# Final per-node message sum moved from fp32 matmuls to bf16 one-hots with messages split in three bf16 parts

A Trainium2 kernel in raw Bass, reviewed for correctness before it was run.

## The reference

~~~python
import numpy as np
import jax
import jax.numpy as jnp
def _softmax(x, axis=-1):
    return jax.nn.softmax(x, axis=axis)
def _gelu(x):
    return jax.nn.gelu(x, approximate=True)
def _silu(x):
    return jax.nn.silu(x)
def _sigmoid(x):
    return jax.nn.sigmoid(x)
def _layernorm(x, axis=-1, eps=1e-05):
    m = jnp.mean(x, axis=axis, keepdims=True)
    v = jnp.var(x, axis=axis, keepdims=True)
    return (x - m) / jnp.sqrt(v + eps)
def _scatter_add(tgt, idx, src, axis=0):
    return tgt.at[idx].add(src)
def _segment_sum(src, seg, n):
    return jax.ops.segment_sum(src, seg, n)
kernel_name = 'mk_gnn_preln_d2_gnn_r8_a7d9f8'
def setup_inputs(seed: int=0):
    np.random.seed(seed)
    _w = jnp.asarray
    def _rec_inputs():
        import jax
        import jax.numpy as jnp
        _gk = jax.random.key(seed)
        x = -0.0005121 + 1.001 * jax.random.normal(jax.random.fold_in(_gk, 1), (12500, 32), jnp.float32)
        src = jax.random.randint(jax.random.fold_in(_gk, 2), (400000,), 0, 12500, jnp.int32)
        dst = jnp.minimum((12500 * jax.random.uniform(jax.random.fold_in(_gk, 3), (400000,)) ** 2.0).astype(jnp.int32), 99999)
        _o = jnp.argsort(dst, stable=True)
        src = src[_o]
        dst = dst[_o]
        edge_attr_16 = -3.57403e-05 + 0.999761 * jax.random.normal(jax.random.fold_in(_gk, 11), (400000, 16), jnp.float32)
        edge_weight = jax.random.uniform(jax.random.fold_in(_gk, 14), (400000,), jnp.float32, 0.0, 0.999999)
        return (x, src, dst, edge_attr_16, edge_weight)
    x, src, dst, edge_attr_16, edge_weight = _rec_inputs()
    def _L0_gnn_setup():
        import jax, jax.numpy as jnp
        import numpy as np
        N_ATOMS = 12500
        N_EDGES = 37500
        ATOM_DIM = 32
        BOND_DIM = 16
        STEPS = 4
        def _gru_cell(x, h, W_ih, W_hh, b_ih, b_hh):
            gi = x @ W_ih.T + b_ih
            gh = h @ W_hh.T + b_hh
            i_r, i_z, i_n = jnp.split(gi, 3, axis=-1)
            h_r, h_z, h_n = jnp.split(gh, 3, axis=-1)
            r = jax.nn.sigmoid(i_r + h_r)
            z = jax.nn.sigmoid(i_z + h_z)
            n = jnp.tanh(i_n + r * h_n)
            return (1.0 - z) * n + z * h
        key = jax.random.key(seed)
        ks = jax.random.split(key, 8)
        atom_features = jax.random.normal(ks[0], (N_ATOMS, ATOM_DIM), dtype=jnp.float32)
        bond_features = jax.random.normal(ks[1], (N_EDGES, BOND_DIM), dtype=jnp.float32)
        pair_indices = jax.random.randint(ks[2], (N_EDGES, 2), 0, N_ATOMS, dtype=jnp.int64 if jax.config.jax_enable_x64 else jnp.int32)
        W_bond = jax.random.normal(ks[3], (BOND_DIM, ATOM_DIM * ATOM_DIM), dtype=jnp.float32) * 0.05
        b_bond = jnp.zeros((ATOM_DIM * ATOM_DIM,), dtype=jnp.float32)
        W_ih = jax.random.normal(ks[4], (3 * ATOM_DIM, ATOM_DIM), dtype=jnp.float32) * 0.1
        W_hh = jax.random.normal(ks[5], (3 * ATOM_DIM, ATOM_DIM), dtype=jnp.float32) * 0.1
        b_ih = jnp.zeros((3 * ATOM_DIM,), dtype=jnp.float32)
        b_hh = jnp.zeros((3 * ATOM_DIM,), dtype=jnp.float32)
        return {'atom_features': atom_features, 'bond_features': bond_features, 'pair_indices': pair_indices, 'W_bond': W_bond, 'b_bond': b_bond, 'W_ih': W_ih, 'W_hh': W_hh, 'b_ih': b_ih, 'b_hh': b_hh}
    _L0_gnn_all = _L0_gnn_setup()
    _L0_gnn_in = {k: v for k, v in _L0_gnn_all.items() if k in ('W_bond', 'b_bond', 'W_ih', 'W_hh', 'b_ih', 'b_hh')}
    del _L0_gnn_all
    def _L1_gnn_setup():
        import jax, jax.numpy as jnp
        import numpy as np
        N_NODES = 12500
        N_EDGES = 200000
        D_FEAT = 32
        key = jax.random.key(seed)
        k1, k2, k3 = jax.random.split(key, 3)
        x = jax.random.normal(k1, (N_NODES, D_FEAT), dtype=jnp.float32)
        edge_index = jax.random.randint(k2, (2, N_EDGES), 0, N_NODES, dtype=jnp.int64)
        edge_weight = jax.random.uniform(k3, (N_EDGES,), dtype=jnp.float32)
        return {'x': x, 'edge_index': edge_index, 'edge_weight': edge_weight}
    _L1_gnn_all = _L1_gnn_setup()
    _L1_gnn_in = {k: v for k, v in _L1_gnn_all.items() if k in ()}
    del _L1_gnn_all
    return {'x': x, 'src': src, 'dst': dst, 'edge_attr_16': edge_attr_16, 'edge_weight': edge_weight, 'L0_gnn_W_bond': _L0_gnn_in['W_bond'], 'L0_gnn_b_bond': _L0_gnn_in['b_bond'], 'L0_gnn_W_ih': _L0_gnn_in['W_ih'], 'L0_gnn_W_hh': _L0_gnn_in['W_hh'], 'L0_gnn_b_ih': _L0_gnn_in['b_ih'], 'L0_gnn_b_hh': _L0_gnn_in['b_hh']}
def reference(x, src, dst, edge_attr_16, edge_weight, L0_gnn_W_bond, L0_gnn_b_bond, L0_gnn_W_ih, L0_gnn_W_hh, L0_gnn_b_ih, L0_gnn_b_hh):
    import jax
    import jax.numpy as jnp
    def _L0_gnn_ref(atom_features, bond_features, pair_indices, W_bond, b_bond, W_ih, W_hh, b_ih, b_hh):
        import jax, jax.numpy as jnp
        import numpy as np
        N_ATOMS = 12500
        N_EDGES = 37500
        ATOM_DIM = 32
        BOND_DIM = 16
        STEPS = 4
        def _gru_cell(x, h, W_ih, W_hh, b_ih, b_hh):
            gi = x @ W_ih.T + b_ih
            gh = h @ W_hh.T + b_hh
            i_r, i_z, i_n = jnp.split(gi, 3, axis=-1)
            h_r, h_z, h_n = jnp.split(gh, 3, axis=-1)
            r = jax.nn.sigmoid(i_r + h_r)
            z = jax.nn.sigmoid(i_z + h_z)
            n = jnp.tanh(i_n + r * h_n)
            return (1.0 - z) * n + z * h
        n_atoms, d = atom_features.shape
        edge_mats = (bond_features @ W_bond + b_bond).reshape(-1, d, d)
        dst = pair_indices[:, 0]
        nbr = pair_indices[:, 1]
        h = atom_features
        for _ in range(STEPS):
            msg = jnp.einsum('eij,ej->ei', edge_mats, h[nbr])
            agg = jax.ops.segment_sum(msg, dst, num_segments=n_atoms)
            h = _gru_cell(agg, h, W_ih, W_hh, b_ih, b_hh)
        return h
    def _L1_gnn_ref(x, edge_index, edge_weight):
        import jax, jax.numpy as jnp
        import numpy as np
        N_NODES = 12500
        N_EDGES = 200000
        D_FEAT = 32
        num_nodes = x.shape[0]
        row, col = (edge_index[0], edge_index[1])
        deg = jax.ops.segment_sum(jnp.ones_like(edge_weight), col, num_segments=num_nodes)
        deg_inv_sqrt = jnp.where(deg > 0, jax.lax.rsqrt(deg), 0.0)
        norm = deg_inv_sqrt[row] * edge_weight * deg_inv_sqrt[col]
        msgs = x[row] * norm[:, None]
        out = jax.ops.segment_sum(msgs, col, num_segments=num_nodes)
        return out
    edge_index = jnp.stack([src, dst])
    edge_index_t = jnp.stack([src, dst], axis=1)
    h = jnp.maximum(_layernorm(x, axis=-1), 0.0)
    x = x + _L0_gnn_ref(h, edge_attr_16, edge_index_t, L0_gnn_W_bond, L0_gnn_b_bond, L0_gnn_W_ih, L0_gnn_W_hh, L0_gnn_b_ih, L0_gnn_b_hh)
    h = jnp.maximum(_layernorm(x, axis=-1), 0.0)
    x = x + _L1_gnn_ref(h, edge_index, edge_weight)
    return x
_drawn_inputs = setup_inputs
def setup_inputs(seed=0):
    import zlib
    import numpy as np
    out = dict(_drawn_inputs(seed))
    spreads = {'L0_gnn_b_bond': (0.0, 0.1), 'L0_gnn_b_ih': (0.0, 0.1), 'L0_gnn_b_hh': (0.0, 0.1)}
    factors = {}
    for name, (base, spread) in spreads.items():
        noise = np.random.default_rng([zlib.crc32(name.encode()), seed]).standard_normal(out[name].shape)
        drawn = base * np.exp(spread * noise) if base else spread * noise
        out[name] = jnp.asarray(drawn.astype(out[name].dtype))
    for name, factor in factors.items():
        out[name] = (out[name] * factor).astype(out[name].dtype)
    return out
~~~

## The kernel before

This version passed the check below.

Parts that the change does not touch are left out, as marked.

~~~python
from contextlib import ExitStack
import concourse.bass as bass
from concourse import mybir
F32 = mybir.dt.float32
BF16 = mybir.dt.bfloat16
I32 = mybir.dt.int32
ALU = mybir.AluOpType
ACT = mybir.ActivationFunctionType
AX = mybir.AxisListType
P = 128
STEPS = 4
CH = 4
NQ = 4
QP = P // NQ
CPT = QP // CH
J1 = 25
JG = 5
J2 = 16
J3 = P // CPT
GI = 4
GB = 7
BIG = 1 << 23
EPS = 1e-5
W_ONE, W_DST, W_WEIGHT, W_POS_D, W_LO_D, W3 = 16, 17, 18, 19, 20, 21
K1 = 17
def up(a, b):
    return -(-a // b) * b
class Chain:
    def __init__(self, engine, sem, base=0):
        self.engine, self.sem, self.base, self.n = engine, sem, base, 0
    def __call__(self, instruction):
        instruction.then_inc(self.sem, 1)
        self.n += 1
        self.engine.wait_ge(self.sem, self.base + self.n)
def pairs(engine, total, body):
    with engine.Fori(0, total // 2) as i:
        body(i * 2, 0, i)
        body(i * 2 + 1, 1, i)
    if total % 2:
        body(total - 1, 0, total // 2)
def pairs_after_first(engine, total, body):
    body(0, 0, 0, True)
    if total > 2:
        with engine.Fori(0, (total - 1) // 2) as i:
            body(i * 2 + 1, 1, i, False)
            body(i * 2 + 2, 0, i + 1, False)
    if total % 2 == 0:
        body(total - 1, 1, total // 2 - 1, False)
def gnn_program(nc, x, src, dst, attr, weight, w_bond, b_bond, w_ih, w_hh, b_ih, b_hh, out):
    N, D = x.shape
    E = src.shape[0]
    KA = attr.shape[1]
    assert D == 32 and KA == 16 and E % (P * J1) == 0
    HB = up(N, P) // P
    HG = up(HB, GB)
    NG = HG // GB
    T1 = E // P
    IT1 = T1 // J1
    T2 = up(T1 + HB, 2 * J2)
    IT2 = T2 // J2
    T3 = up(-(-(E + N * (CH - 1)) // P), 2 * GI * J3)
    IT3 = T3 // J3
    QS = T3 * QP
    QC = QS // CH
    NCH = NQ * QC
    FULL = N // P
    REST = N - FULL * P
    NT = J3 * CPT
    NGR = IT3 // GI
    GW = GI * NT
    assert T3 * P < BIG and T2 * P < BIG and HB <= P and HB * D <= 7 * 512 and NT == P and T2 % 4 == 0
    r3 = nc.dram_tensor("edges_by_node", [T3 * P, W3], F32).ap()
    m2_all = nc.dram_tensor("messages_by_bucket", [T2 * P + GI * P * J3, D + 1], F32).ap()
    m2 = m2_all[0:T2 * P]
    st = nc.dram_tensor("chunk_sums", [NCH, D], F32).ap()
    ht = nc.dram_tensor("h_table", [HG * P, D], F32).ap()
    gx = nc.dram_tensor("g_by_chunk", [NCH, D], F32).ap()
    gs = nc.dram_tensor("g_of_every_chunk", [NCH, D], F32).ap()
    flags = nc.dram_tensor("carry_flags", [NCH, 1], F32).ap()
    outer = ExitStack()
    with outer:
        def sem(name):
            return outer.enter_context(nc.semaphore(name))
        def alloc(stack):
            def sb(name, shape, dt=F32):
                return stack.enter_context(nc.sbuf_tensor(name, shape, dt))
            def pb(name, shape, dt=F32):
                return stack.enter_context(nc.psum_tensor(name, shape, dt))
            return sb, pb
        sb, _ = alloc(outer)
        iota_b = sb("iota_b", [P, P], BF16)
        iota1_b = sb("iota1_b", [P, P], BF16)
        iota1_f = sb("iota1_f", [P, P])
        part_f = sb("part_f", [P, 1])
        ident_f = sb("ident_f", [P, P])
        ident_b = sb("ident_b", [P, P], BF16)
        after_b = sb("after_b", [P, P], BF16)
        rest_b = sb("rest_b", [P, P], BF16)
        before_f = sb("before_f", [P, P])
        before_b = sb("before_b", [P, P], BF16)
        ones_f = sb("ones_f", [P, P])
        minus2 = sb("minus2", [P, 1])
        ones_b = sb("ones_b", [P, P], BF16)
        zrow = sb("zrow", [P, 1])
        pack_d = sb("pack_d", [1, T2 // 4], I32)
        node_s = sb("node_s", [P, P])
# ... lines 107 to 114 left out
        s_seen = sem("waits_seen")
        def hold(engine):
            engine.sem_inc(s_seen, 1)
        def hi_registers(eng, pack, word):
            w = eng.value_load(pack[0:1, bass.ds(word, 1)], min_val=0, max_val=(1 << 28) - 1)
            return [nc.s_assert_within((w // (1 << (7 * k))) % 128, 0, HB - 1,
                                       skip_runtime_bounds_check_because="buckets are numbered below HB")
                    for k in range(4)]
        with ExitStack() as sort:
# ... lines 124 to 129 left out
            def onehots(eng, out, key, width):
                n = out.shape[1]
                return eng.tensor_tensor(out, iota_b[:, 0:width].unsqueeze(1).broadcast_to([P, n, width]),
                                         key.unsqueeze(2).broadcast_to([P, n, width]), ALU.is_equal)
            def of(keys, it):
                return keys[:, bass.ds(it, 1), :].rearrange("p a u -> p (a u)")
            s_keys = sem("keys_loaded")
            s_iota = sem("iotas_made")
# ... lines 138 to 146 left out
            with ExitStack() as c1:
# ... lines 148 to 151 left out
                oh_d = [sb(f"oh_d{b}", [P, J1, P], BF16) for b in range(2)]
                dist = sb("distance", [P, J1, P], BF16)
                key_v = [sb(f"key_v{b}", [P, 3, J1], BF16) for b in range(2)]
                neg = [sb(f"neg_lo_d{b}", [P, J1]) for b in range(2)]
                key_i = sb("key_i", [P, IT1, J1], I32)
                tmp_i = sb("tmp_i", [P, IT1, J1], I32)
                zeros = sb("zeros", [P, 3200])
                one_fill = sb("one_fill", [P, NCH // P])
                iota_f = sb("iota_f", [P, P])
                iota_i = sb("iota_i", [P, P], I32)
                part_i = sb("part_i", [P, 1], I32)
                pnode_s = pb("pnode_s", [P, P])
                pnode_d = pb("pnode_d", [P, P])
                block = c1.enter_context(nc.Block())
                @block.sync
                def _(sp):
                    sp.dma_start(key_i[:], src.rearrange("(i p u) -> p i u", p=P, u=J1)).then_inc(s_keys, 16)
                    sp.wait_ge(s_split, 1)
                    sp.dma_start(key_i[:], dst.rearrange("(i p u) -> p i u", p=P, u=J1)).then_inc(s_keys, 16)
                    sp.wait_ge(s_zero, 1)
                    n = 0
                    for table in (r3, m2, gx):
                        flat = table.rearrange("(p a) w -> p (a w)", p=P)
                        for at in range(0, flat.shape[1], 3200):
                            m = min(3200, flat.shape[1] - at)
                            sp.dma_start(flat[:, at:at + m], zeros[:, 0:m]).then_inc(s_fill, 16)
                            n += 1
                    sp.dma_start(flags.rearrange("(p a) w -> p (a w)", p=P), one_fill[:]).then_inc(s_fill, 16)
                    sp.wait_ge(s_fill, 16 * (n + 1))
                @block.gpsimd
                def _(pool):
                    pool.iota(iota_i[:], [[1, P]], base=0, channel_multiplier=0).then_inc(s_iota, 1)
                    pool.iota(part_i[:], [[1, 1]], base=0, channel_multiplier=1).then_inc(s_iota, 1)
                    pool.memset(zeros[:], 0.0).then_inc(s_iota, 1)
                    pool.memset(one_fill[:], 1.0).then_inc(s_iota, 1)
                    pool.wait_ge(s_iota, 4)
                    pool.sem_inc(s_zero, 1)
                @block.vector
                def _(dve):
                    ch = Chain(dve, s_cv, steps_v[0])
                    dve.wait_ge(s_iota, 2)
                    ch(dve.tensor_copy(iota_f[:], iota_i[:]))
                    ch(dve.tensor_copy(iota_b[:], iota_i[:]))
                    ch(dve.tensor_copy(part_f[:], part_i[:]))
                    ch(dve.tensor_scalar(iota1_f[:], iota_f[:], 1.0, None, ALU.add))
                    ch(dve.tensor_scalar(ident_f[:], iota_f[:], part_f[:, 0:1], None, ALU.is_equal))
                    ch(dve.tensor_copy(ident_b[:], ident_f[:]))
                    ch(dve.tensor_scalar(before_f[:], iota_f[:], part_f[:, 0:1], None, ALU.is_gt))
                    ch(dve.tensor_copy(before_b[:], before_f[:]))
                    ch(dve.tensor_scalar(after_b[:], iota_f[:], part_f[:, 0:1], None, ALU.is_lt))
                    ch(dve.tensor_scalar(rest_b[:], iota_f[:], part_f[:, 0:1], None, ALU.is_le))
                    ch(dve.memset(ones_f[:], 1.0))
                    ch(dve.memset(minus2[:], -2.0))
                    ch(dve.memset(zrow[:], 0.0))
                    ch(dve.memset(oh_s[1][:, 0, :], 0.0))
                    dve.sem_inc(s_const, 1)
                    for keys in (lo_s, hi_s, lo_d, hi_d):
                        ch(dve.memset(keys[:, IT1], 0.0))
                    for n, (hi, lo) in enumerate(((hi_s, lo_s), (hi_d, lo_d))):
                        dve.wait_ge(s_keys, 16 * (n + 1))
                        ch(dve.tensor_scalar(tmp_i[:], key_i[:], 7, None, ALU.logical_shift_right))
                        ch(dve.tensor_copy(hi[:, 0:IT1], tmp_i[:]))
                        ch(dve.tensor_scalar(tmp_i[:], key_i[:], 127, None, ALU.bitwise_and))
                        ch(dve.tensor_copy(lo[:, 0:IT1], tmp_i[:]))
                        dve.sem_inc(s_split, 1)
                    base = steps_v[0] + ch.n
                    def build(it, b, i):
                        dve.wait_ge(s_cnt, it + 1)
                        st_ = Chain(dve, s_cv, it * 3 + base)
                        for k, key in enumerate((lo_s, hi_s, hi_d)):
                            st_(dve.tensor_copy(key_v[b][:, k, :], of(key, it)))
                        onehots(dve, oh_s[b][:], key_v[b][:, 0, :], P)
                        onehots(dve, oh_hs[b][:], key_v[b][:, 1, :], HB)
                        onehots(dve, oh_hd[b][:], key_v[b][:, 2, :], HB).then_inc(s_oh_v, 1)
                    pairs(dve, IT1, build)
                    ch.n += 3 * IT1
                    dve.wait_ge(s_cnt, IT1 + 2)
                    ch(dve.tensor_copy(node_s[:, 0:HB], pnode_s[:, 0:HB]))
                    ch(dve.tensor_copy(node_d[:, 0:HB], pnode_d[:, 0:HB]))
                    steps_v[0] += ch.n
                @block.scalar
                def _(act):
                    act.wait_ge(s_split, 2)
                    def build(it, b, i):
                        act.wait_ge(s_cnt, it + 1)
                        act.mul(neg[b][:], of(lo_d, it), -1.0).then_inc(s_neg, 1)
                        act.wait_ge(s_neg, it + 1)
                        act.wait_ge(s_oh_a, it)
                        for u in range(J1):
                            last = act.activation(dist[:, u, :], iota_b[:], ACT.Abs, bias=neg[b][:, u:u + 1], scale=1.0)
                        last.then_inc(s_dist, 1)
                        act.wait_ge(s_dist, it + 1)
                        act.activation(oh_d[b][:], dist[:], ACT.Relu, bias=ones_f[:, 0:1], scale=-1.0).then_inc(s_oh_a, 1)
                    pairs(act, IT1, build)
                @block.tensor
                def _(pe):
                    pe.wait_ge(s_const, 1)
                    for acc in (pnode_s, pnode_d):
                        clear = pe.matmul(acc[:], oh_s[1][:, 0, :], ident_b[:], start=True, stop=False, skip_group_check=True)
                    clear.then_inc(s_cnt, 2)
                    def count(it, b, i):
                        pe.wait_ge(s_oh_v, it + 1)
                        pe.wait_ge(s_oh_a, it + 1)
                        for u in range(J1):
                            pe.matmul(pnode_s[:, 0:HB], oh_s[b][:, u, :], oh_hs[b][:, u, :], start=False, stop=False, skip_group_check=True)
                            last = pe.matmul(pnode_d[:, 0:HB], oh_d[b][:, u, :], oh_hd[b][:, u, :], start=False, stop=False, skip_group_check=True)
                        last.then_inc(s_cnt, 1)
                    pairs(pe, IT1, count)
            sb, _ = alloc(sort)
# ... lines 261 to 264 left out
            s_pp = sem("sums_in_psum")
            with ExitStack() as c2:
                sb, pb = alloc(c2)
                tile_i = sb("tile_i", [P, T2], I32)
# ... lines 269 to 288 left out
                def _(dve):
# ... lines 290 to 300 left out
                    ch(dve.tensor_tensor_scan(starts[:], one, t1[:], 0.0, ALU.mult, ALU.add))
                    ch(dve.tensor_tensor(starts[:], starts[:], t1[:], ALU.subtract))
                    product("transpose", ps[0:HB, 0:P], starts[:])
                    ch(dve.tensor_copy(tb[0:HB, :], ps[0:HB, 0:1]))
# ... lines 305 to 324 left out
                    ch(dve.tensor_tensor_scan(first[:], one, colsum[:], 0.0, ALU.mult, ALU.add))
                    ch(dve.tensor_tensor(first[:], first[:], colsum[:], ALU.subtract))
                    product(ps[:, 0:HB], before_f[:], nchunk[:])
                    ch(dve.tensor_tensor(first[:], first[:], ps[:, 0:HB], ALU.add))
# ... lines 329 to 347 left out
                def _(pe):
                    for n, job in enumerate(jobs):
# ... lines 350 to 352 left out
                        else:
                            pe.matmul(job[0], job[1], job[2], start=True, stop=True).then_inc(s_pp, 1)
            s_ld = [sem(f"edges_loaded{b}") for b in range(2)]
            s_row = sem("rows_made")
# ... lines 357 to 376 left out
            with ExitStack() as c3:
# ... lines 378 to 408 left out
                LS = QP.bit_length() - 1
                L3 = J3.bit_length() - 1
                L2 = J2.bit_length() - 1
                def ring(b, u):
                    return (b * J1 + u) % 2
                @block.sync
                def _(sp):
                    def load(it, b, i):
                        sp.wait_ge(s_row, it + 1)
                        e = bass.ds(it * (P * J1), P * J1)
                        sp.dma_start(at_[b][:], attr[e, :].rearrange("(p u) k -> p u k", p=P)).then_inc(s_ld[b], 16)
                        sp.dma_start(wt[b][:], weight[e].rearrange("(p u) -> p u", p=P)).then_inc(s_ld[b], 16)
# ... lines 421 to 423 left out
                def _(pe):
                    pe.matmul(nextf[:, 0:HB], ident_f[:], slots[:], start=True, stop=False, skip_group_check=True)
                    pe.matmul(nextb[:, 0:HB], ident_f[:], starts[:], start=True, stop=False, skip_group_check=True).then_inc(s_init, 1)
                    def body(it, b, i):
                        def turn(u):
# ... lines 429 to 434 left out
                            pe.transpose(ptp[k][:, 0, :], o_lo[b][:, u, :], ident_b[:]).then_inc(s_tp, 1)
                        def rest(u):
                            pe.wait_ge(s_bxr, it * J1 + u + 1)
                            pe.matmul(nextb[:, 0:HB], rest_b[:], o_bd[b][:, u, :], start=False, stop=False, skip_group_check=True)
                        turn(0)
                        for u in range(J1):
# ... lines 441 to 445 left out
                            pe.matmul(nextb[:, 0:HB], before_b[:], o_bd[b][:, u, :], start=False, stop=False,
                                      skip_group_check=True).then_inc(s_bx, 1)
                            if u + 1 < J1:
                                turn(u + 1)
                            pe.wait_ge(s_ev, t + 3)
                            pe.matmul(psame[k][:, 0:P], row_of[:, u, :], key_t[b][:], start=True, stop=True).then_inc(s_same, 1)
                            pe.wait_ge(s_nf, t + 1)
                            pe.matmul(nextf[:, 0:HB], o_lo[b][:, u, :], o_hi[b][:, u, :], start=False, stop=False,
                                      skip_group_check=True).then_inc(s_add, 1)
                            pe.matmul(plook[k][:, 0:HB], ot_f[k][:], nfs[k][:], start=True, stop=True).then_inc(s_look, 1)
                        rest(J1 - 1)
                    pe.sem_inc(s_look, 2)
                    pairs(pe, IT1, body)
                @block.scalar
                def _(act):
# ... lines 461 to 475 left out
                    def body(it, b, i):
                        def copy(u):
                            t, k = it * J1 + u, ring(b, u)
                            act.wait_ge(s_tp, t + 1)
                            if u == 0:
                                act.copy(key_t[b][:], ptp[k][0:2 * J1, 1, :])
                            act.copy(ot_f[k][:], ptp[k][:, 0, :]).then_inc(s_ev, 1)
                        copy(0)
                        for u in range(J1):
                            t, k = it * J1 + u, ring(b, u)
                            act.wait_ge(s_add, t)
                            act.copy(nfs[k][:], nextf[:, 0:HB]).then_inc(s_nf, 1)
                            if u + 1 < J1:
                                copy(u + 1)
# ... lines 490 to 503 left out
                def _(dve):
                    KP = 18
                    AHEAD = 3
# ... lines 507 to 528 left out
                    def build(it, b, u):
                        dve.tensor_scalar(o_lo[b][:, u, :], iota_b[:], key_f[b][:, 0, u:u + 1], None, ALU.is_equal)
                        dve.tensor_scalar(o_hi[b][:, u, 0:HB], iota_b[:, 0:HB], key_f[b][:, 1, u:u + 1], None, ALU.is_equal).then_inc(s_ob, 1)
                    def place_r3_a(ch, b):
                        ch(dve.tensor_tensor(slot[:], look[b][:], rep_[b][:], ALU.add))
# ... lines 534 to 601 left out
                def _(pool):
                    for h in range(HB):
                        pool.indirect_dma_start(
                            out=flags, out_offset=bass.IndirectOffsetOnAxis(ap=flag_at[:, h:h + 1], axis=0),
                            in_=zrow[:], in_offset=None, bounds_check=NCH - 1, oob_is_err=False).then_inc(s_flag, 16)
                    def scatter(it, b, i):
                        pool.wait_ge(s_row, it + 3)
# ... lines 609 to 619 left out
        with lay:
# ... lines 621 to 740 left out
            GPB = 2
            NB = J3 // GPB
            RING = 4
            KC = K1 * CPT
            with ExitStack() as c7:
# ... lines 746 to 778 left out
                def _(sp):
                    def step(s):
                        def group(n0, ng, b, i, g, past):
                            for j in range(GI):
                                sp.wait_ge(s_a, n0 + j + 1)
                                sp.wait_ge(s_hb, n0 + j + 1)
                                sp.dma_start(rec[j][:], rows3[bass.ds(g * GI + j, 1)].rearrange("a p w -> (a p) w")).then_inc(s_rec[j], 16)
                            sp.wait_ge(s_scan, ng + 1)
                            sp.dma_start(fl[b][:], flag_rows[bass.ds(g, 1)].rearrange("a q c -> (a q) c")
# ... lines 788 to 801 left out
                def _(pool):
                    def step(s):
# ... lines 804 to 822 left out
                        for g in range(NG):
                            for h in range(g * GB, (g + 1) * GB):
                                pool.indirect_dma_start(
                                    out=sums[:, h, :], out_offset=None, in_=st,
                                    in_offset=bass.IndirectOffsetOnAxis(ap=last_chunk[:, h:h + 1], axis=0)).then_inc(s_g[g], 16)
                    nsteps(pool, step)
                @block.vector
                def _(dve):
                    K = 2 * (NQ - 1) * NG + 3 * NG
# ... lines 832 to 918 left out
                def _(pe):
# ... lines 920 to 922 left out
                    def step(s):
                        def weigh(ng, b, copied, part):
# ... lines 925 to 929 left out
                            if part == GI - 1:
                                last.then_inc(s_msg, 1)
                        def turn_scan(ng, b):
                            pe.wait_ge(s_scan, ng + 3)
                            pe.wait_ge(s_sc, ng + 1)
                            hold(pe)
                            for t in range(GI):
                                last = pe.transpose(px[:, t, :], sc[b][:, t * NT:(t + 1) * NT], ident_f[:])
                            last.then_inc(s_tr, 1)
                        def group(n0, ng, b, i, g_, past):
                            for j in range(GI):
                                pe.wait_ge(s_a, n0 + (j + GI + 1))
                                pe.wait_ge(s_hb, n0 + (j + GI + 1))
                                for g in range(NB):
# ... lines 944 to 948 left out
                                    for u in range(g * GPB, (g + 1) * GPB):
                                        at = (u - g * GPB) * KC
                                        last = pe.matmul(pt[g % RING][:, at:at + KC], hq[j % 2][:, u, :, :].rearrange("p q d -> p (q d)"),
                                                         am[j % 2][:, u, :, :].rearrange("p k c -> p (k c)"), start=True, stop=True)
                                    last.then_inc(s_t, 1)
                        groups_of_step(pe, s, group)
                        turn_scan(s * NGR + NGR - 2, 0)
# ... lines 956 to 958 left out
                        for g in range(NG):
                            pe.wait_ge(s_agg, s * NG + g + 1)
                            pe.wait_ge(s_ct, s * NG + g)
                            for h in range(GB):
                                last = pe.transpose(pt[h // 4][0:2 * D + 2, (h % 4) * P:(h % 4 + 1) * P],
                                                    cat[:, g * GB + h, :], ident_f[:])
                            last.then_inc(s_catt, 1)
                            pe.wait_ge(s_ct, s * NG + g + 1)
                            pe.wait_ge(s_pre, s * NG + g)
                            for h in range(GB):
                                last = pe.matmul(pg[:, h, :], ct[:, h, :], wx[:], start=True, stop=True)
                            last.then_inc(s_gate, 1)
                    nsteps(pe, step)
                @block.scalar
                def _(act):
                    act.sem_inc(s_ts, RING)
                    act.sem_inc(s_sc, 1)
                    def step(s):
                        def store(ng, b, uses, g_):
                            act.wait_ge(s_tr, ng + 3)
                            act.wait_ge(s_st[b], uses * (16 * GI))
                            act.copy(sct[b][:], px[:]).then_inc(s_sc, 1)
                            act.wait_ge(s_sc, ng + 2)
                            for t in range(GI):
                                act.dma_start(st_rows[bass.ds(g_ * GI + t, 1)].rearrange("a c q d -> (a c) q d"),
                                              sct[b][:, t, :].rearrange("c (q d) -> c q d", d=D)).then_inc(s_st[b], 16)
                        def group(n0, ng, b, i, g_, past):
                            act.wait_ge(s_msg, ng + 1)
                            for j in range(GI):
                                for g in range(NB):
# ... lines 989 to 992 left out
                                    at = j * NT + g * w
                                    act.copy(ts[b][:, :, at:at + w].rearrange("p k (u c) -> p u k c", c=CPT),
                                             pt[g % RING][:, 0:GPB * KC].rearrange("p (u k c) -> p u k c", u=GPB, k=K1)
                                             ).then_inc(s_ts, 1)
# ... lines 997 to 999 left out
                        for g in range(NG):
                            act.wait_ge(s_catt, s * NG + g + 1)
                            act.wait_ge(s_gate, s * NG + g)
                            act.copy(ct[:, 0:4, :], pt[0][0:2 * D + 2, :].rearrange("p (h l) -> p h l", l=P))
                            act.copy(ct[:, 4:GB, :], pt[1][0:2 * D + 2, 0:(GB - 4) * P].rearrange("p (h l) -> p h l", l=P)).then_inc(s_ct, 1)
                            act.wait_ge(s_gate, s * NG + g + 1)
                            act.wait_ge(s_new, s * NG + g)
# ... lines 1007 to 1033 left out
            with ExitStack() as c8:
# ... lines 1035 to 1053 left out
                MP = 6
                def message_groups(eng, spread, rows):
                    spread(0, 0, 0)
                    with eng.Fori(0, NGR // 2 - 1) as i:
                        spread(i * 2 + 1, 1, i)
                        rows(i * 2, 0, i)
# ... lines 1060 to 1065 left out
                def _(sp):
# ... lines 1067 to 1071 left out
                    def spread(g, b, i):
                        sp.wait_ge(s_gt, g + 1)
                        for j in range(GI):
                            sp.dma_start(gl[b][:, j, :].rearrange("c (q d) -> c q d", d=D),
                                         gx_rows[bass.ds(g * GI + j, 1)].rearrange("a c q d -> (a c) q d")).then_inc(s_gl[b], 16)
                        sp.wait_ge(s_gsc, g + 1)
                        sp.dma_start(fl[b][:], flag_rows[bass.ds(g, 1)].rearrange("a q c -> (a q) c")
                                     .unsqueeze(1).broadcast_to([NQ, QP, GW])).then_inc(s_fl2[b], 16)
                    def rows(g, b, i):
                        for j in range(GI):
                            sp.wait_ge(s_mm, (g * GI + j) * MP + MP)
                            sp.dma_start(rec[j][:], rows3[bass.ds(g * GI + j, 1)].rearrange("a p w -> (a p) w")).then_inc(s_rl[j], 16)
                            if j == 0:
                                sp.wait_ge(s_gst[b], i * (16 * GI) + 16 * GI)
                            sp.dma_start(ge[j][:].rearrange("p u d -> p (u d)"),
                                         gs_chunks[bass.ds(g * GI + j, 1)].rearrange("a k w -> (a k) w")
                                         .unsqueeze(1).broadcast_to([NQ * CPT, CH, J3 * D])).then_inc(s_ge[j], 16)
                    message_groups(sp, spread, rows)
# ... lines 1090 to 1148 left out
                def _(act):
# ... lines 1150 to 1153 left out
                    def spread(g, b, i):
                        act.wait_ge(s_gtb, g + 3)
                        act.wait_ge(s_gst[b], i * (16 * GI))
                        act.copy(gc[b][:], pgb[:]).then_inc(s_gc, 1)
                        act.wait_ge(s_gc, g + 2)
                        for t in range(GI):
                            act.dma_start(gs_rows[bass.ds(g * GI + t, 1)].rearrange("a k q d -> (a k) q d"),
                                          gc[b][:, t, :].rearrange("c (q d) -> c q d", d=D)).then_inc(s_gst[b], 16)
                    message_groups(act, spread, lambda g, b, i: None)
                    for b in range(2):
                        act.wait_ge(s_gst[b], 16 * GI * (NGR // 2))
                @block.tensor
                def _(pe):
                    pe.wait_ge(s_sv, 1)
                    pe.matmul(pgb[:, 0, 0:1], sv[:].rearrange("p q d -> p (q d)"), ones_f[:, 0:1], start=True, stop=True).then_inc(s_ini, 1)
                    pe.sem_inc(s_gt, 2)
                    pe.sem_inc(s_gtb, 2)
                    def spread(g, b, i):
                        pe.wait_ge(s_gl[b], i * (16 * GI) + 16 * GI)
                        pe.wait_ge(s_gsc, g + 2)
                        hold(pe)
                        for j in range(GI):
                            last = pe.transpose(pgt[:, j * NT:(j + 1) * NT], gl[b][:, j, :], ident_f[:])
                        last.then_inc(s_gt, 1)
                        pe.wait_ge(s_gpm, g + 1)
                        pe.wait_ge(s_gc, g + 1)
                        hold(pe)
                        for j in range(GI):
                            last = pe.transpose(pgb[:, j, :], gpm[:, j, :], ident_f[:])
                        last.then_inc(s_gtb, 1)
                    message_groups(pe, spread, lambda g, b, i: None)
                @block.gpsimd
                def _(pool):
                    pool.wait_ge(s_g7, 1)
                    for h in range(HB):
                        pool.indirect_dma_start(
                            out=gx, out_offset=bass.IndirectOffsetOnAxis(ap=flag_at[:, h:h + 1], axis=0),
                            in_=sums[:, h, :], in_offset=None, bounds_check=NCH - 1, oob_is_err=False).then_inc(s_gs, 16)
                    def rows(g, b, i):
                        for j in range(GI):
                            pool.wait_ge(s_mm, (g * GI + j) * MP + (MP * GI + MP))
                            hold(pool)
                            for u in range(J3):
                                pool.indirect_dma_start(
                                    out=m2_all, out_offset=bass.IndirectOffsetOnAxis(ap=ix[j][:, u:u + 1], axis=0),
                                    in_=ms[j][:, u, :], in_offset=None).then_inc(s_ms[j], 16)
                    message_groups(pool, lambda g, b, i: None, rows)
                    for j in range(GI):
                        pool.wait_ge(s_ms[j], 16 * J3 * NGR)
            s_ldn = [sem(f"messages_loaded{b}") for b in range(2)]
            s_on = sem("onehots_n")
            s_sum = sem("messages_summed")
            s_acc0 = sem("sums_cleared")
            s_z8 = sem("zeros_8")
            s_y = sem("y_made")
            s_out = sem("out_stored")
            rows8 = m2.rearrange("(i p u) w -> i p (u w)", p=P, u=J2)
            with ExitStack() as c9:
                sb, pb = alloc(c9)
                mr = [sb(f"mr{b}", [P, J2, D + 1]) for b in range(2)]
                on = [sb(f"on{b}", [P, J2, P]) for b in range(2)]
                zero = sb("zero8", [P, 512])
                y = sb("y", [P, HB, D])
                acc = pb("node_sums", [P, 7 * 512])
                block = c9.enter_context(nc.Block())
                G = J2 // 4
                @block.sync
                def _(sp):
                    def load(it, b, i):
                        sp.wait_ge(s_sum, it + 1)
                        sp.dma_start(mr[b][:], rows8[bass.ds(it, 1)].rearrange("a p w -> (a p) w")).then_inc(s_ldn[b], 16)
                    pairs(sp, IT2, load)
                    sp.wait_ge(s_y, 1)
                    n = 0
                    if FULL:
                        sp.dma_start(node_rows(out, FULL * P), y[:, 0:FULL, :]).then_inc(s_out, 16)
                        n += 16
                    if REST:
                        sp.dma_start(out[FULL * P:N, :], y[0:REST, FULL, :]).then_inc(s_out, 16)
                        n += 16
                    sp.wait_ge(s_out, n)
                @block.vector
                def _(dve):
                    dve.memset(zero[:], 0.0).then_inc(s_z8, 1)
                    def build(it, b, i):
                        dve.wait_ge(s_ldn[b], i * 16 + 16)
                        dve.wait_ge(s_sum, it + 1)
                        for u in range(J2):
                            last = dve.tensor_scalar(on[b][:, u, :], iota1_f[:], mr[b][:, u, D:D + 1], None, ALU.is_equal)
                        last.then_inc(s_on, 1)
                    pairs(dve, IT2, build)
                    dve.wait_ge(s_sum, IT2 + 2)
                    ch = Chain(dve, s_cv, steps_v[0])
                    ch(dve.tensor_tensor(y[:], acc[:, 0:HB * D].rearrange("p (h d) -> p h d", d=D),
                                         dis[:, 0:HB].unsqueeze(2).broadcast_to([P, HB, D]), ALU.mult))
                    dve.tensor_tensor(y[:], y[:], xs[:, 0:HB, :], ALU.add).then_inc(s_y, 1)
                @block.tensor
                def _(pe):
                    pe.sem_inc(s_sum, 2)
                    pe.wait_ge(s_z8, 1)
                    for k in range(7):
                        pe.matmul(acc[:, 512 * k:512 * k + 512], zero[:, 0:P], zero[:], start=True, stop=False, skip_group_check=True)
                    def body(it, b, i):
                        regs = [hi_registers(pe, pack_d, it * G + g) for g in range(G)]
                        pe.wait_ge(s_on, it + 1)
                        for u in range(J2):
                            last = pe.matmul(acc[:, bass.ds(regs[u // 4][u % 4] * D, D)], on[b][:, u, :], mr[b][:, u, 0:D],
                                             start=False, stop=False, skip_group_check=True)
                        last.then_inc(s_sum, 1)
                    pairs(pe, IT2, body)
_INS = ["x", "src", "dst", "edge_attr_16", "edge_weight", "L0_gnn_W_bond", "L0_gnn_b_bond", "L0_gnn_W_ih",
        "L0_gnn_W_hh", "L0_gnn_b_ih", "L0_gnn_b_hh"]
def kernel(**inputs):
    import numpy as _np
    import concourse.bacc as _bacc
    from concourse import mybir as _mybir
    from concourse.bass_utils import run_bass_kernel_spmd as _run
    nc = _bacc.Bacc("TRN2", target_bir_lowering=False, num_devices=1)
    arrays, args = {}, []
    for name in _INS:
        a = _np.ascontiguousarray(inputs[name])
        arrays[f"in_{name}_dram"] = a
        args.append(nc.dram_tensor(f"in_{name}_dram", a.shape, _mybir.dt.from_np(a.dtype), kind="ExternalInput").ap())
    shape = inputs["x"].shape
    args.append(nc.dram_tensor("out_0_dram", shape, _mybir.dt.float32, kind="ExternalOutput").ap())
    gnn_program(nc, *args)
    r = _run(nc, [arrays], core_ids=[0])
    return r.results[0]["out_0_dram"]
~~~

## The change

The last phase sums messages by node with one-hot matmuls, which used fp32 operands on TensorE. The change makes the one-hots bf16 and splits each fp32 message into three bf16 parts whose sum restores the full mantissa, so three bf16 matmuls replace one fp32 matmul. ScalarE rounds the first and second parts while VectorE computes the remainders and the one-hots. The work is double-buffered over the same two slots as the loads.

~~~diff
--- before.py
+++ after.py
@@ -57,8 +57,9 @@
     T1 = E // P
     IT1 = T1 // J1
     T2 = up(T1 + HB, 2 * J2)
     IT2 = T2 // J2
+    assert IT2 % 2 == 0
     T3 = up(-(-(E + N * (CH - 1)) // P), 2 * GI * J3)
     IT3 = T3 // J3
     QS = T3 * QP
     QC = QS // CH
@@ -193,8 +194,9 @@
                     ch(dve.tensor_copy(iota_f[:], iota_i[:]))
                     ch(dve.tensor_copy(iota_b[:], iota_i[:]))
                     ch(dve.tensor_copy(part_f[:], part_i[:]))
                     ch(dve.tensor_scalar(iota1_f[:], iota_f[:], 1.0, None, ALU.add))
+                    ch(dve.tensor_copy(iota1_b[:], iota1_f[:]))
                     ch(dve.tensor_scalar(ident_f[:], iota_f[:], part_f[:, 0:1], None, ALU.is_equal))
                     ch(dve.tensor_copy(ident_b[:], ident_f[:]))
                     ch(dve.tensor_scalar(before_f[:], iota_f[:], part_f[:, 0:1], None, ALU.is_gt))
                     ch(dve.tensor_copy(before_b[:], before_f[:]))
@@ -1201,8 +1203,12 @@
                     for j in range(GI):
                         pool.wait_ge(s_ms[j], 16 * J3 * NGR)
             s_ldn = [sem(f"messages_loaded{b}") for b in range(2)]
             s_on = sem("onehots_n")
+            s_p1 = sem("first_parts")
+            s_r1 = sem("first_rests")
+            s_p2 = sem("second_parts")
+            s_p3 = sem("third_parts")
             s_sum = sem("messages_summed")
             s_acc0 = sem("sums_cleared")
             s_z8 = sem("zeros_8")
             s_y = sem("y_made")
@@ -1210,9 +1216,11 @@
             rows8 = m2.rearrange("(i p u) w -> i p (u w)", p=P, u=J2)
             with ExitStack() as c9:
                 sb, pb = alloc(c9)
                 mr = [sb(f"mr{b}", [P, J2, D + 1]) for b in range(2)]
-                on = [sb(f"on{b}", [P, J2, P]) for b in range(2)]
+                on = [sb(f"on{b}", [P, J2, P], BF16) for b in range(2)]
+                parts = [sb(f"message_parts{b}", [P, 3, J2, D], BF16) for b in range(2)]
+                rest = [sb(f"message_rest{b}", [P, J2, D]) for b in range(2)]
                 zero = sb("zero8", [P, 512])
                 y = sb("y", [P, HB, D])
                 acc = pb("node_sums", [P, 7 * 512])
                 block = c9.enter_context(nc.Block())
@@ -1236,18 +1244,40 @@
                 def _(dve):
                     dve.memset(zero[:], 0.0).then_inc(s_z8, 1)
                     def build(it, b, i):
                         dve.wait_ge(s_ldn[b], i * 16 + 16)
+                        dve.wait_ge(s_p1, it + 1)
+                        dve.tensor_tensor(rest[b][:], mr[b][:, :, 0:D], parts[b][:, 0], ALU.subtract).then_inc(s_r1, 1)
                         dve.wait_ge(s_sum, it + 1)
                         for u in range(J2):
-                            last = dve.tensor_scalar(on[b][:, u, :], iota1_f[:], mr[b][:, u, D:D + 1], None, ALU.is_equal)
+                            last = dve.tensor_scalar(on[b][:, u, :], iota1_b[:], mr[b][:, u, D:D + 1], None, ALU.is_equal)
                         last.then_inc(s_on, 1)
+                        dve.wait_ge(s_p2, it + 1)
+                        dve.tensor_tensor(parts[b][:, 2], rest[b][:], parts[b][:, 1], ALU.subtract).then_inc(s_p3, 1)
                     pairs(dve, IT2, build)
                     dve.wait_ge(s_sum, IT2 + 2)
                     ch = Chain(dve, s_cv, steps_v[0])
                     ch(dve.tensor_tensor(y[:], acc[:, 0:HB * D].rearrange("p (h d) -> p h d", d=D),
                                          dis[:, 0:HB].unsqueeze(2).broadcast_to([P, HB, D]), ALU.mult))
                     dve.tensor_tensor(y[:], y[:], xs[:, 0:HB, :], ALU.add).then_inc(s_y, 1)
+                @block.scalar
+                def _(act):
+                    def first_part(it, b, i):
+                        act.wait_ge(s_ldn[b], i * 16 + 16)
+                        act.wait_ge(s_sum, it + 1)
+                        act.copy(parts[b][:, 0], mr[b][:, :, 0:D]).then_inc(s_p1, 1)
+                    def second_part(it, b):
+                        act.wait_ge(s_r1, it + 1)
+                        act.copy(parts[b][:, 1], rest[b][:]).then_inc(s_p2, 1)
+                    first_part(0, 0, 0)
+                    with act.Fori(0, IT2 // 2 - 1) as i:
+                        second_part(i * 2, 0)
+                        first_part(i * 2 + 1, 1, i)
+                        second_part(i * 2 + 1, 1)
+                        first_part(i * 2 + 2, 0, i + 1)
+                    second_part(IT2 - 2, 0)
+                    first_part(IT2 - 1, 1, IT2 // 2 - 1)
+                    second_part(IT2 - 1, 1)
                 @block.tensor
                 def _(pe):
                     pe.sem_inc(s_sum, 2)
                     pe.wait_ge(s_z8, 1)
@@ -1255,11 +1285,14 @@
                         pe.matmul(acc[:, 512 * k:512 * k + 512], zero[:, 0:P], zero[:], start=True, stop=False, skip_group_check=True)
                     def body(it, b, i):
                         regs = [hi_registers(pe, pack_d, it * G + g) for g in range(G)]
                         pe.wait_ge(s_on, it + 1)
+                        pe.wait_ge(s_p3, it + 1)
+                        hold(pe)
                         for u in range(J2):
-                            last = pe.matmul(acc[:, bass.ds(regs[u // 4][u % 4] * D, D)], on[b][:, u, :], mr[b][:, u, 0:D],
-                                             start=False, stop=False, skip_group_check=True)
+                            for k in range(3):
+                                last = pe.matmul(acc[:, bass.ds(regs[u // 4][u % 4] * D, D)], on[b][:, u, :], parts[b][:, k, u, :],
+                                                 start=False, stop=False, skip_group_check=True)
                         last.then_inc(s_sum, 1)
                     pairs(pe, IT2, body)
 _INS = ["x", "src", "dst", "edge_attr_16", "edge_weight", "L0_gnn_W_bond", "L0_gnn_b_bond", "L0_gnn_W_ih",
         "L0_gnn_W_hh", "L0_gnn_b_ih", "L0_gnn_b_hh"]
~~~

## The check

The check is the build for the chip, then a run in the instruction-level simulator with its race detector on. The run must end, and the outputs must be finite and agree with the reference within bounds. The ways it can end:

A. it passes
B. a data race: two accesses to the same memory (SBUF, PSUM or DRAM) that nothing orders, a PSUM bank conflict among them
C. a semaphore race: a wait that different increments can meet, or an increment or clear that is not ordered with a wait and can change what the wait sees
D. deadlock or hang: instructions wait on each other for ever, whether the build finds the cycle, the simulator stops, or the run times out
E. NaN or inf turns up in an output or on the way
F. wrong values: finite, but they differ from the reference by more than the check allows
G. a read of memory that was never written or still holds another tile's data, or an access out of bounds
H. the build refuses the kernel: no space, an operand or instruction that the hardware rules do not allow, or a check of the builder such as low-precision accumulation
I. the chip stops the program with an error

## The review, before the run

**Counts.** T1 = 3125, HB = 98, T2 = up(3223, 32) = 3232 and IT2 = 202. The new `assert IT2 % 2 == 0` holds. ScalarE runs `first_part(0)`, then 100 trips of second(2i), first(2i+1), second(2i+1), first(2i+2). The tail is second(200), first(201), second(201). Each part therefore runs once per `it`, in order. `s_p1`, `s_p2`, `s_r1` and `s_p3` each have one incrementing engine, rise by one per trip, and are waited at `it + 1`. `s_ldn[0]` in `first_part(i * 2 + 2, 0, i + 1)` is waited at 16(i+1)+16, which is right for the third and later loads.

**`mr[b]`.** ScalarE and VectorE read it; TensorE no longer does. The load of `it` waits `s_sum >= it + 1`. With the initial 2, that means body `it-2` has ended. That body waited `s_on` and `s_p3`, and `s_p3` follows `s_p2`, `s_r1` and `s_p1`. All readers are done before the reload.

**`parts[b]`.**
- Part 0 is written after ScalarE's own `act.wait_ge(s_sum, it + 1)`.
- Part 1 comes later on the same engine, so that wait covers it too.
- Part 2 is written after VectorE's `s_sum` wait.
- TensorE reads all three after `pe.wait_ge(s_p3, it + 1)`, which carries `s_p1` and `s_p2` through VectorE.

**`rest[b]`.** This is the place that deserves the least trust, because VectorE writes it before its own `dve.wait_ge(s_sum, it + 1)`. Its readers at `it-2` are ScalarE's second copy and VectorE's second subtraction. VectorE already waited for the copy through `s_p2`. The subtraction incremented `s_p3`, which body `it-2` awaited. That body raised `s_sum`, which gates the load whose `s_ldn[b]` VectorE waits on before the write. The order is transitive and complete. The same-engine read after write of `rest[b]` is also closed: VectorE's `s_p2` wait follows a ScalarE copy that waited on `s_r1`.

**`on[b]`.** It is written after `s_sum` and read after `s_on`, as before.

**Deadlock.** Second(it) needs only VectorE's first subtraction, which needs first(it). First(it) needs load `it` and body `it-2`. Body `it-2` needs build `it-2`, whose last need is second(it-2), already issued. There is no cycle, and the first two loads start on the initial 2.

**Constants.** `iota1_b` lies in the outer stack and is filled from `iota1_f` in the first block by a chained step. Chain bases come from `ch.n` and `steps_v[0]`, so the extra step shifts them consistently. Values 1 to 128 are exact in bf16. Empty rows hold key 0 and match nothing.

**Numerics.** Part 0 is rounded to bf16, and the remainder is taken from the value actually stored. Three 8-bit significands cover 24 bits, so the split is essentially exact in fp32. Sums stay in fp32 PSUM.

**PSUM.** `acc` is cleared by fp32 `start=True` matmuls over seven full banks, then accumulated with `start=False`. Clearing in fp32 and adding in bf16 already occurs for `nextf`. Each 32-column output stays in one bank. VectorE reads only after `s_sum` reaches IT2 + 2, and ScalarE never touches PSUM here.

**Build.**
- Both matmul operands are bf16.
- bf16 `iota` against an fp32 pointer scalar is already used for `o_lo`.
- VectorE converts each stream to fp32, so a bf16 and an fp32 operand can be subtracted.
- No reduction has a bf16 output.
- Per-partition SBUF in this stack goes from 35,200 to 37,248 bytes, which is little beside the message phase.
- Four more semaphores are needed. The total cannot be counted from the visible lines.
- `hold(pe)` increments `s_seen`, on which no visible line waits.

**Uninitialised reads.** The bucket table is zero-filled first, and each part is written before use.

Chances: A 92%, B 2%, C 1%, D 1%, E 0.5%, F 1%, G 0.5%, H 1.5%, I 0.5%.

Forecast: A

## The result

The version passed the check.

## An earlier try

An earlier version of this change read memory that it had not written, or went out of bounds:

~~~text
RuntimeError: Attempt to read data for sbuf tensor iota1_b (id: 7) accessed memory that's uninitialized
~~~

From that version to this one:

~~~diff
--- before.py
+++ after.py
@@ -189,18 +189,19 @@
                     pool.sem_inc(s_zero, 1)
                 @block.vector
                 def _(dve):
                     ch = Chain(dve, s_cv, steps_v[0])
                     dve.wait_ge(s_iota, 2)
                     ch(dve.tensor_copy(iota_f[:], iota_i[:]))
                     ch(dve.tensor_copy(iota_b[:], iota_i[:]))
                     ch(dve.tensor_copy(part_f[:], part_i[:]))
                     ch(dve.tensor_scalar(iota1_f[:], iota_f[:], 1.0, None, ALU.add))
+                    ch(dve.tensor_copy(iota1_b[:], iota1_f[:]))
                     ch(dve.tensor_scalar(ident_f[:], iota_f[:], part_f[:, 0:1], None, ALU.is_equal))
                     ch(dve.tensor_copy(ident_b[:], ident_f[:]))
                     ch(dve.tensor_scalar(before_f[:], iota_f[:], part_f[:, 0:1], None, ALU.is_gt))
                     ch(dve.tensor_copy(before_b[:], before_f[:]))
                     ch(dve.tensor_scalar(after_b[:], iota_f[:], part_f[:, 0:1], None, ALU.is_lt))
                     ch(dve.tensor_scalar(rest_b[:], iota_f[:], part_f[:, 0:1], None, ALU.is_le))
                     ch(dve.memset(ones_f[:], 1.0))
                     ch(dve.memset(minus2[:], -2.0))
                     ch(dve.memset(zrow[:], 0.0))
~~~

## Which parts matter

Each of these was run through the same check:

- the change without its part at lines 1240 to 1244 (from `dve.wait_ge(s_sum, it + 1)`) of the kernel before: deadlocked ("DeadlockException: Deadlock detected! / simulate(): machine quiescent with 6 timeline(s) still parked — deadlock: /   core 0 I-10770: parked on SemWait { wait: SyncWait { sync_type: semaphore, id: 226, ant_name: Some("first_rests"), wait_mode: sem_ge_reg, wait_value: None, wait_reg: Some("Activation_tmp_10767") }, receive_overhead_ns: 8 }")
- the change without its part at lines 1250 to 1261 (from `@block.tensor`) of the kernel before: was refused by the build ("AssertionError: matmul: lhsT has dtype dt.bfloat16 and rhs dt.float32; when either input is float32 or float32r both must have the same dtype (the compiler back end fails NEFF generation with NCC_IBIR034 "Mixing of 32-bit and non-32-bit Matmult inputs not supported"); tensor_copy one operand into a tile of the other's dtype /   line 1262, in gnn_program: @block.tensor /   line 1275, in _: pairs(pe, IT2, body)")

## Why

**The constant `iota1_b`.** It is allocated in the outer stack, and an allocation puts nothing in it. The new one-hots read it in `dve.tensor_scalar(on[b][:, u, :], iota1_b[:], mr[b][:, u, D:D + 1], None, ALU.is_equal)`. The earlier try lacked the line `ch(dve.tensor_copy(iota1_b[:], iota1_f[:]))` and stopped with "Attempt to read data for sbuf tensor iota1_b (id: 7) accessed memory that's uninitialized". That one line is the only difference between the failing try and the passing version. As a `Chain` step it waits for its own completion, and later chain bases follow because they are taken from `ch.n` and `steps_v[0]`.

**The hand-offs between VectorE and ScalarE.** For each slot the order is:
- ScalarE's `first_part` raises `s_p1`.
- VectorE's first subtraction raises `s_r1`.
- ScalarE's `second_part` raises `s_p2`.
- VectorE's second subtraction raises `s_p3`.

With VectorE's share left out, the run deadlocked with ScalarE parked on "first_rests". Without the subtraction nothing raises `s_r1`. ScalarE's first wait on it is in `second_part(i * 2, 0)` on the first trip of its loop, after `first_part(0, 0, 0)`. No holder stands behind that wait; the increment is simply absent. In the full version each of the four semaphores has one producer and one increment per `it`, over 202 trips.

**ScalarE's order.** `second_part(it)` stands before `first_part(it + 1)` and `first_part(it + 2)`. The wait `act.wait_ge(s_sum, it + 1)` in `first_part(it + 2)` needs body `it` done, which needs `s_p3`, `s_p2` and so `second_part(it)`. Had `first_part(it + 2)` come first in ScalarE's stream, it would wait for work queued behind itself. Not run. The tail is written for an even trip count, which `assert IT2 % 2 == 0` enforces.

**Reuse of the buffers.** `s_sum` starts at 2, so `s_sum >= it + 1` means body `it - 2` has finished.
- `parts[b]`: ScalarE waits on `s_sum` before part 0, and part 1 follows on the same engine. VectorE waits on `s_sum` before part 2.
- `rest[b]`: VectorE writes it ahead of its own `s_sum` wait. It has already passed `dve.wait_ge(s_p1, it + 1)`, and ScalarE raised that only after its own `s_sum` wait.
- `mr[b]`: TensorE no longer reads it. Both remaining readers finish before `s_p3`, which the body waits on before it raises `s_sum`.

VectorE raises `s_on` before it makes part 2, so TensorE also needs `pe.wait_ge(s_p3, it + 1)`. A version lacking only that wait was not run.

**Operand types.** Making `on` bf16 rules out fp32 for the other matmul operand. Without the part that holds the ScalarE block and the TensorE edits, the build refused: "matmul: lhsT has dtype dt.bfloat16 and rhs dt.float32". The passing version feeds `parts[b][:, k, u, :]`.

**Numerics.** Each remainder is taken from the value that was stored, so the next part corrects the rounding error of the one before. Three 8-bit significands cover fp32's 24 bits, and the sums stay in fp32 PSUM. The check compared outputs only within bounds; exactness of the split and a version with fewer parts were not run.

**Not settled.** Whether the added `hold(pe)` is needed is unknown: the run that left it out stopped earlier, at the dtype refusal. No run shows a gain in speed.

## On a chip

The single increment on the last of 48 matmuls per body has to stand for all of them; the Trainium skill's page "TensorE: Matmul & The Clock Gate" says matmuls start and complete in program order, which supports it. The page "PSUM — Partial Sum Buffer" gives the `has_written` behaviour that the seven clearing matmuls and the `start=False` sums depend on. Nothing shown gives a chip run or the time of three bf16 matmuls against one fp32 matmul.

## The review in hindsight

The forecast was right. The deciding steps were the count that each hand-off semaphore "rise[s] by one per trip" and the search for a writer of every new operand: "`iota1_b` lies in the outer stack and is filled from `iota1_f` in the first block by a chained step". The earlier try failed at exactly that place, and the deadlocked run confirms that the hand-off chain carries the loop.

The trace of `rest[b]` was correct but took the long way, through the load and `s_ldn[b]`. A shorter proof lies in the code: VectorE waits on `s_p1`, which ScalarE raises only after its own `s_sum` wait.

For `hold(pe)` the review recorded only that no visible line waits on `s_seen`; why it is there stays open.

## What to carry to other kernels

When a change switches an operand to another copy of a constant, find the instruction that fills that copy, since an existing allocation does not mean it was ever written. When one operand of a matmul goes from fp32 to bf16, change the other in the same edit, or the build refuses the mix. When work is split between two engines in a ping-pong, list for every semaphore the one producer and its increments per trip, because one missing producer parks the whole loop.
